# A change to a kernel

A Trainium2 kernel in Tile for eight cores. Each change is traced through the code before it is run; then its result is given, and at the end why.

## The reference

~~~python
import numpy as np
import jax
import jax.numpy as jnp
def _softmax(x, axis=-1):
    return jax.nn.softmax(x, axis=axis)
def _gelu(x):
    return jax.nn.gelu(x, approximate=True)
def _silu(x):
    return jax.nn.silu(x)
def _sigmoid(x):
    return jax.nn.sigmoid(x)
def _layernorm(x, axis=-1, eps=1e-05):
    m = jnp.mean(x, axis=axis, keepdims=True)
    v = jnp.var(x, axis=axis, keepdims=True)
    return (x - m) / jnp.sqrt(v + eps)
def _scatter_add(tgt, idx, src, axis=0):
    return tgt.at[idx].add(src)
def _segment_sum(src, seg, n):
    return jax.ops.segment_sum(src, seg, n)
kernel_name = 'mk_seq_preln_d1_jaxref_r4_0fe826'
def setup_float32(seed: int=0):
    np.random.seed(seed)
    _w = jnp.asarray
    def _L0_attn_setup():
        import jax, jax.numpy as jnp
        import numpy as np
        N_HEADS = 16
        key = jax.random.key(0)
        ks = jax.random.split(key, 6)
        B, C, E = (2, 512, 256)
        s = 1.0 / np.sqrt(E)
        return {'x': jax.random.normal(ks[0], (B, C, E), jnp.float32), 'Wq': jax.random.normal(ks[1], (E, E), jnp.float32) * s, 'Wk': jax.random.normal(ks[2], (E, E), jnp.float32) * s, 'Wv': jax.random.normal(ks[3], (E, E), jnp.float32) * s, 'Wo': jax.random.normal(ks[4], (E, E), jnp.float32) * s, 'bo': jnp.zeros((E,), jnp.float32)}
    _L0_attn_in = _L0_attn_setup()
    def _L0_ffn_setup():
        import jax, jax.numpy as jnp
        import numpy as np
        BLOCK_SIZE = 32
        FP6_E2M3_MAX = 7.5
        def _build_fp6_e2m3_grid():
            vals = set()
            for bits in range(64):
                s = bits >> 5 & 1
                e = bits >> 3 & 3
                m = bits & 7
                v = m / 8.0 if e == 0 else (1.0 + m / 8.0) * 2.0 ** (e - 1)
                vals.add(-v if s else v)
            return np.array(sorted(vals), dtype=np.float32)
        _GRID = jnp.asarray(_build_fp6_e2m3_grid())
        def _nearest_on_grid(x, grid):
            idx = jnp.clip(jnp.searchsorted(grid, x), 0, grid.shape[0] - 1)
            idx_lo = jnp.maximum(idx - 1, 0)
            v_hi = grid[idx]
            v_lo = grid[idx_lo]
            return jnp.where(jnp.abs(x - v_lo) <= jnp.abs(x - v_hi), v_lo, v_hi)
        def _mx_quantize(t, eps=1e-30):
            rows, K = t.shape
            blocks = t.reshape(rows, K // BLOCK_SIZE, BLOCK_SIZE)
            scales = jnp.maximum(jnp.max(jnp.abs(blocks), axis=-1) / FP6_E2M3_MAX, eps)
            q = _nearest_on_grid(blocks / scales[..., None], _GRID)
            return (q, scales)
        key = jax.random.key(0)
        k1, k2, k3 = jax.random.split(key, 3)
        x = jax.random.normal(k1, (8, 2048, 256), dtype=jnp.float32)
        weight = jax.random.normal(k2, (256, 256), dtype=jnp.float32) * 0.02
        bias = jax.random.normal(k3, (256,), dtype=jnp.float32) * 0.02
        return {'x': x, 'weight': weight, 'bias': bias}
    _L0_ffn_in = _L0_ffn_setup()
    _d = {'L0_attn_x': _L0_attn_in['x'], 'L0_attn_Wq': _L0_attn_in['Wq'], 'L0_attn_Wk': _L0_attn_in['Wk'], 'L0_attn_Wv': _L0_attn_in['Wv'], 'L0_attn_Wo': _L0_attn_in['Wo'], 'L0_attn_bo': _L0_attn_in['bo'], 'L0_ffn_weight': _L0_ffn_in['weight'], 'L0_ffn_bias': _L0_ffn_in['bias']}
    _x0 = _d['L0_attn_x']
    _d['L0_attn_x'] = jax.random.normal(jax.random.fold_in(jax.random.key(0), 1), (4, 2048, 256), dtype=_x0.dtype)
    del _x0
    return _d
def reference_float32(L0_attn_x, L0_attn_Wq, L0_attn_Wk, L0_attn_Wv, L0_attn_Wo, L0_attn_bo, L0_ffn_weight, L0_ffn_bias):
    def _L0_attn_ref(x, Wq, Wk, Wv, Wo, bo):
        import jax, jax.numpy as jnp
        import numpy as np
        N_HEADS = 16
        B, C, E = x.shape
        H = N_HEADS
        D = E // H
        q = (x @ Wq).reshape(B, C, H, D).transpose(0, 2, 1, 3)
        k = (x @ Wk).reshape(B, C, H, D).transpose(0, 2, 1, 3)
        v = (x @ Wv).reshape(B, C, H, D).transpose(0, 2, 1, 3)
        scores = jnp.einsum('bhqd,bhkd->bhqk', q, k)
        causal = jnp.tril(jnp.ones((C, C), dtype=bool))
        scores = jnp.where(causal, scores, -jnp.inf)
        attn = jax.nn.softmax(scores / jnp.sqrt(jnp.float32(E)), axis=-1)
        ctx = jnp.einsum('bhqk,bhkd->bhqd', attn, v)
        ctx = ctx.transpose(0, 2, 1, 3).reshape(B, C, E)
        return ctx @ Wo + bo
    def _L0_ffn_ref(x, weight, bias):
        import jax, jax.numpy as jnp
        import numpy as np
        BLOCK_SIZE = 32
        FP6_E2M3_MAX = 7.5
        def _build_fp6_e2m3_grid():
            vals = set()
            for bits in range(64):
                s = bits >> 5 & 1
                e = bits >> 3 & 3
                m = bits & 7
                v = m / 8.0 if e == 0 else (1.0 + m / 8.0) * 2.0 ** (e - 1)
                vals.add(-v if s else v)
            return np.array(sorted(vals), dtype=np.float32)
        _GRID = jnp.asarray(_build_fp6_e2m3_grid())
        def _nearest_on_grid(x, grid):
            idx = jnp.clip(jnp.searchsorted(grid, x), 0, grid.shape[0] - 1)
            idx_lo = jnp.maximum(idx - 1, 0)
            v_hi = grid[idx]
            v_lo = grid[idx_lo]
            return jnp.where(jnp.abs(x - v_lo) <= jnp.abs(x - v_hi), v_lo, v_hi)
        def _mx_quantize(t, eps=1e-30):
            rows, K = t.shape
            blocks = t.reshape(rows, K // BLOCK_SIZE, BLOCK_SIZE)
            scales = jnp.maximum(jnp.max(jnp.abs(blocks), axis=-1) / FP6_E2M3_MAX, eps)
            q = _nearest_on_grid(blocks / scales[..., None], _GRID)
            return (q, scales)
        batch_shape = x.shape[:-1]
        in_features = x.shape[-1]
        x2 = x.astype(jnp.float32).reshape(-1, in_features)
        w2 = weight.astype(jnp.float32)
        xq, xs = _mx_quantize(x2)
        wq, ws = _mx_quantize(w2)
        xd = (xq * xs[..., None]).reshape(x2.shape)
        wd = (wq * ws[..., None]).reshape(w2.shape)
        out = xd @ wd.T + bias
        return out.reshape(*batch_shape, -1)
    x = L0_attn_x
    x = x + _L0_attn_ref(_layernorm(x, axis=-1), L0_attn_Wq, L0_attn_Wk, L0_attn_Wv, L0_attn_Wo, L0_attn_bo)
    x = x + _L0_ffn_ref(_layernorm(x, axis=-1), L0_ffn_weight, L0_ffn_bias)
    return x
_drawn_inputs = setup_float32
def setup_float32(seed=0):
    import zlib
    import numpy as np
    out = dict(_drawn_inputs(seed))
    spreads = {'L0_attn_bo': (0.0, 0.1)}
    factors = {'L0_ffn_bias': 2.938}
    for name, (base, spread) in spreads.items():
        noise = np.random.default_rng([zlib.crc32(name.encode()), seed]).standard_normal(out[name].shape)
        drawn = base * np.exp(spread * noise) if base else spread * noise
        out[name] = jnp.asarray(drawn.astype(out[name].dtype))
    for name, factor in factors.items():
        out[name] = (out[name] * factor).astype(out[name].dtype)
    return out
def setup_inputs():
    return {k: jnp.asarray(v).astype(jnp.bfloat16) for k, v in setup_float32(0).items()}
def reference(**inputs):
    out = reference_float32(**{k: v.astype(jnp.float32) for k, v in inputs.items()})
    return jax.tree.map(lambda v: v.astype(jnp.bfloat16), out)
~~~

## The kernel

This version passes the check below. Parts that the changes do not touch are left out, as marked.

~~~python
from concourse import mybir
import concourse.bass as bass
from concourse.kernels.custom_comms.mesh import tile_mesh_allgather_device
A = mybir.AluOpType
F = mybir.dt.float32
B = mybir.dt.bfloat16
I = mybir.dt.int32
AF = mybir.ActivationFunctionType
X = mybir.AxisListType.X
ET = mybir.EngineType
GROUPS = [list(range(8))]
NT = 16
EPS = 1e-5
VW = 18
CHUNKS = [[0, 1], [2, 3], [4, 5], [6], [7]]
LAG = 3
PE_PART = "pe"
NWARM = 8
SUM_MIN, SUM_MAX = 1e-18, 1e18
def input_shard_spec():
    return {"L0_attn_x": (("core_a", "core_b"), None, None)}
def kernel(tc, ins, outs):
# ... lines 23 to 27 left out
    with (
        tc.sbuf_pool(name="cst", bufs=1) as cp,
        tc.psum_pool(name="ps", bufs=1) as pp,
    ):
        wk = tc.sbuf_pool(name="wk", bufs=2)
# ... lines 33 to 35 left out
        xall = cp.tile([128, NT, 256], B, name="xall")
        xv = x[0].rearrange("(t r) e -> r t e", r=128)
        w = {n: cp.tile([128, 2, 258 if n == "o" else 256], B, name="w" + n) for n in "qkvo"}
        wfs = cp.tile([128, 2, 256], B, name="wfs")
# ... lines 40 to 48 left out
        bo1 = cp.tile([128, 1, 258], B, name="bo1")
        nc.vector.memset(bo1[:], 0.0)
        nc.sync.dma_start(out=bo1[0:1, 0, 0:256], in_=bo[:].rearrange("(o n) -> o n", o=1))
        bf1 = cp.tile([128, 1, 256], B, name="bf1")
        nc.vector.memset(bf1[:], 0.0)
        nc.sync.dma_start(out=bf1[0:1, 0], in_=bf[:].rearrange("(o n) -> o n", o=1))
        par = nc.sync.snap(nc.sync.partition_id() % 2)
        qpar = nc.tensor.snap(nc.tensor.partition_id() % 2)
        mpar = nc.gpsimd.snap(nc.gpsimd.partition_id() % 2)
        xq = cp.tile([128, 8, 256], B, name="xq")
        xqv = x[0].rearrange("(u i h) e -> i h u e", u=8, h=2)
        nc.sync.dma_start(out=xq[:], in_=xqv[:, bass.ds(par, 1), :, :])
        scratch = cp.tile([128, 512], B, name="scratch")
        nc.vector.memset(scratch[:], 0.0)
        ident = cp.tile([128, 128], B, name="ident")
        nc.gpsimd.memset(ident[:], 0.0)
        nc.gpsimd.affine_select(out=ident[:], in_=ident[:], compare_op=A.not_equal, fill=1.0, base=0,
                                pattern=[[-1, 128]], channel_multiplier=1)
        pm = cp.tile([128, 2], F, name="pm")
        it = cp.tile([128, 1], I, name="it")
# ... lines 69 to 72 left out
        epsc = cp.tile([128, 1], F, name="epsc")
        nc.vector.memset(epsc[:], EPS)
        tri = cp.tile([128, 2, 64], B, name="tri")
# ... lines 76 to 78 left out
        mask = cp.tile([128, 64], B, name="mask")
        nc.gpsimd.tensor_copy(mask[:], tri[:, bass.ds(mpar, 1), :].rearrange("p o q -> p (o q)"))
        ones = cp.tile([128, 128], B, name="ones")
        nc.gpsimd.memset(ones[:], 0.0)
        nc.gpsimd.memset(ones[0:1, :], 1.0)
        vaug = cp.tile([128, NT, 16, VW], B, name="vaug")
        nc.gpsimd.memset(vaug[:, 0:4, :, 16:18], 1.0)
        phs = []
        for i in range(6):
            ph = cp.tile([128, 2, 2, 2, 128], B, name=f"ph{i}")
# ... lines 89 to 91 left out
        xnT = cp.tile([128, 2, NT * 128], B, name="xnT")
        kT = cp.tile([128, 2, NT * 128], B, name="kT")
        qT = cp.tile([128, 2, 2, 1024], B, name="qT")
        xT2 = xnT[:].rearrange("p e (i h) -> p e i h", h=2)
        def stats(g):
            st = wp.tile([128, 4, 6], F, name="st")
            mv = wp.tile([128, 4, 2], F, name="mv", bufs=3)
            for i in range(4):
                nc.vector.bn_stats(st[:, i], xall[:, 4 * g + i])
            for i in range(4):
                nc.vector.bn_aggr(mv[:, i], st[:, i])
            return mv
        def normed(g, mv, rs):
            xn = wp.tile([128, 4, 256], B, name="xn")
            for i in range(4):
                nc.vector.tensor_scalar(xn[:, i], xall[:, 4 * g + i], mv[:, i, 0:1], rs[:, i : i + 1],
                                        op0=A.subtract, op1=A.mult)
            return xn
        def transposed(g, xn):
            tp = pp.tile([128, 2, 512], B, name="tp", tag="m", bufs=1)
            for i in range(4):
                for e in range(2):
                    nc.tensor.transpose(tp[:, e, 128 * i : 128 * i + 128],
                                        xn[:, i, 128 * e : 128 * e + 128], ident[:])
            return tp
        def k_mm(g, m, ps):
            cs = slice(512 * g, 512 * g + 512)
            for e in range(2):
                nc.tensor.matmul(ps, lhsT=w["k"][:, e, 128 * m : 128 * m + 128], rhs=xnT[:, e, cs],
                                 start=e == 0, stop=e == 1)
        def q_mm(g, m, ps):
            for e in range(2):
                nc.tensor.matmul(ps, lhsT=w["q"][:, e, 128 * m : 128 * m + 128],
                                 rhs=xT2[:, e, 256 * g : 256 * g + 256, bass.ds(qpar, 1)], start=e == 0, stop=e == 1)
        def q_evac(g, hp, ms, ps):
            nc.vector.tensor_scalar(qT[:, hp, ms, 256 * g : 256 * g + 256], ps, pm[:, hp : hp + 1], None, op0=A.mult)
        def v_mm(g, t2, ps):
            for i in range(2):
                t = 4 * g + 2 * t2 + i
                for e in range(2):
                    nc.tensor.matmul(ps[:, i], lhsT=xnT[:, e, 128 * t : 128 * t + 128], rhs=w["v"][:, e],
                                     start=e == 0, stop=e == 1)
        def v_evac(g, t2, ps):
            t = 4 * g + 2 * t2
            nc.vector.tensor_copy(vaug[:, t : t + 2, :, 0:16], ps.rearrange("p t (h d) -> p t h d", d=16))
        def first_stage():
            cs = slice(0, 512)
            warm = pp.tile([128, 512], F, name="warm", tag="s", bufs=3)
            for i in range(NWARM):
                nc.tensor.matmul(warm[:], lhsT=scratch[:, 0:128], rhs=scratch[:], start=True, stop=True)
            st = wp.tile([128, 4, 6], F, name="st")
            mv = wp.tile([128, 4, 2], F, name="mv", bufs=3)
            rss = [wp.tile([128, 2], F, name=f"rs0_{j}") for j in range(2)]
            def root(j):
                for i in (2 * j, 2 * j + 1):
                    nc.vector.bn_aggr(mv[:, i], st[:, i])
                nc.scalar.activation(rss[j][:], mv[:, 2 * j : 2 * j + 2, 1], AF.Sqrt, bias=epsc[:])
            xns = [wp.tile([128, 256], B, name=f"xn0_{i}", bufs=1) for i in range(4)]
            def norm(i):
                nc.vector.tensor_scalar(xns[i][:], xall[:, i], mv[:, i, 0:1], rss[i // 2][:, i % 2 : i % 2 + 1],
                                        op0=A.subtract, op1=A.mult)
# ... lines 153 to 159 left out
            dummy = wp.tile([128, 1], F, name="dummy")
# ... lines 161 to 166 left out
            tps = [pp.tile([128, 512], B, name="tp0", tag=t, bufs=1) for t in ("m", "ctx")]
            for i in range(4):
                for e in range(2):
                    nc.tensor.transpose(tps[e][:, 128 * i : 128 * i + 128], xns[i][:, 128 * e : 128 * e + 128], ident[:])
            nc.vector.tensor_copy(xnT[:, 0, cs], tps[0][:])
            nc.scalar.copy(xnT[:, 1, cs], tps[1][:])
            psk = pp.tile([128, 512], F, name="psk0", tag="s", bufs=3)
            k_mm(0, 0, psk[:])
            nc.scalar.copy(kT[:, 0, cs], psk[:])
            psq = pp.tile([128, 256], F, name="psq0", tag="s", bufs=3)
            q_mm(0, 0, psq[:])
            st = wp.tile([128, 4, 6], F, name="st")
            mv1 = wp.tile([128, 4, 2], F, name="mv", bufs=3)
# ... lines 180 to 188 left out
        def second_stage(mv):
            psk = pp.tile([128, 512], F, name="psk1", tag="m", bufs=1)
            k_mm(0, 1, psk[:])
            psq = pp.tile([128, 256], F, name="psq1", tag="ctx", bufs=1)
            q_mm(0, 1, psq[:])
            vh, t = newton_start(mv[:, :, 1], 4)
            rs = wp.tile([128, 4], F, name="rs")
# ... lines 196 to 200 left out
            psv = [pp.tile([128, 2, 256], F, name="psv0", tag=t, bufs=1) for t in ("m", "ctx")]
# ... lines 202 to 208 left out
        def newton_start(var, n):
            vh = wp.tile([128, n], F, name=f"rs_v{n}")
            nc.vector.tensor_scalar(vh[:], var, 1.0, EPS, op0=A.mult, op1=A.add)
            t = wp.tile([128, n], I, name=f"rs_t{n}")
            nc.vector.tensor_single_scalar(t[:], vh[:].bitcast(I), 1, op=A.logical_shift_right)
            nc.vector.tensor_scalar(t[:], t[:], -1.0, 1597463007.0, op0=A.mult, op1=A.add)
            return vh, t
        def newton_end(y, vh, t, n):
            cur = t[:].bitcast(F)
            for i in range(2):
                a = wp.tile([128, n], F, name=f"rs_a{n}")
                nc.gpsimd.tensor_tensor(a[:], cur, cur, op=A.mult)
                nc.gpsimd.tensor_tensor(a[:], a[:], vh[:], op=A.mult)
                nc.gpsimd.tensor_scalar(a[:], a[:], -0.5, 1.5, op0=A.mult, op1=A.add)
                nc.gpsimd.tensor_tensor(y, cur, a[:], op=A.mult)
                cur = y
        def stage_in(g):
            st = wp.tile([128, 4, 6], F, name="st")
            mv = wp.tile([128, 4, 2], F, name="mv", bufs=3)
# ... lines 228 to 233 left out
            rs = wp.tile([128, 4], F, name="rs")
# ... lines 235 to 240 left out
        def project_in(g, xn):
# ... lines 242 to 246 left out
            psq = pp.tile([128, 2, 256], F, name="psq", tag="m", bufs=1)
# ... lines 248 to 250 left out
            qr = wp.tile([128, 2, 256], B, name="qr")
            nc.vector.tensor_copy(qr[:], psq[:])
            for hp in range(2):
                (nc.vector if g == 1 else nc.gpsimd).tensor_scalar(
                    qT[:, hp, :, 256 * g : 256 * g + 256], qr[:], pm[:, hp : hp + 1], 0.0, op0=A.mult, op1=A.add)
            scored.add(("q", g))
            for m in range(2):
                yield PE_PART
                ps = pp.tile([128, 512], F, name="psk", tag="m", bufs=1)
# ... lines 260 to 263 left out
            for t2 in range(2):
                yield PE_PART
                ps = pp.tile([128, 2, 256], F, name="psv", tag="m", bufs=1)
# ... lines 267 to 273 left out
        def pool_done(ns):
            pool_free[0] = max(pool_free[0], clock[0]) + ns
            return pool_free[0] - clock[0] + 800
        def blocks(v):
            return v.rearrange("p (b k) -> p b k", k=32)
        def scales(v, n, tag):
            bm = wp.tile([128, 8 * n], F, name=f"{tag}bm{n}")
            nc.vector.tensor_reduce(bm[:], blocks(v), axis=X, op=A.max, apply_absolute_value=True)
            return bm
        def quantize(eng, v, n, bm, rs, rs75, xd, tag):
            for _ in quantized(eng, v, n, bm, rs, rs75, xd, tag):
                pass
        def quantized(eng, v, n, bm, rs, rs75, xd, tag):
            sc = wp.tile([128, 8 * n], F, name=f"{tag}sc{n}")
            ri = wp.tile([128, 8 * n], F, name=f"{tag}ri{n}")
            if rs is None:
                nc.vector.tensor_scalar(sc[:], bm[:], 1.0 / 7.5, 1e-30, op0=A.mult, op1=A.max)
                nc.vector.reciprocal(ri[:], sc[:])
            else:
                for i in range(n):
                    cs = slice(8 * i, 8 * i + 8)
# ... lines 295 to 299 left out
            t = wp.tile([128, 256 * n], F, name=f"{tag}t{n}")
# ... lines 301 to 303 left out
            c = wp.tile([128, 256 * n], F, name=f"{tag}c{n}")
            nc.vector.tensor_single_scalar(c[:].bitcast(I), t[:].bitcast(I), 0x7F800000, op=A.bitwise_and)
            nc.vector.tensor_scalar(c[:], c[:], 1.0, 1.5 * 2.0**20, op0=A.max, op1=A.mult)
            u = wp.tile([128, 256 * n], F, name=f"{tag}u{n}")
# ... lines 308 to 311 left out
        wdT = cp.tile([128, 2, 256], B, name="wdT")
        def stage_w():
            wv = wp.tile([128, 512], F, name="wv")
            nc.gpsimd.tensor_copy(wv[:], wfs[:].rearrange("p m n -> p (m n)"))
            yield pool_done(1500), False, False, 2800, 0
            wd = wp.tile([128, 512], B, name="wd")
# ... lines 318 to 320 left out
            tp = pp.tile([128, 2, 2, 128], B, name="tpw", tag="m", bufs=1)
            for m in range(2):
                for e in range(2):
                    nc.tensor.transpose(tp[:, e, m], wd[:, 256 * m + 128 * e : 256 * m + 128 * e + 128], ident[:])
            yield 0, True, True, 400, 0
            nc.vector.tensor_copy(wdT[:].rearrange("p e (m n) -> p e m n", m=2), tp[:])
            scored.add("wd")
        every = cp.tile([128, 8, 8, 256], B, name="every")
        oh = out.rearrange("n (u i h) e -> u h i n e", u=8, h=2)
        ov = out.rearrange("n (u i h) e -> u i n (h e)", u=8, h=2)
        ctxs = [cp.tile([128, 256], B, name=f"ctxs{i}") for i in range(8)]
        def ctx_T(us, es, cT):
            n = len(us)
            tp = pp.tile([128, len(es), n, 128], B, name=f"tpc{n}", tag="m", bufs=1)
            for j, e in enumerate(es):
                for i, u in enumerate(us):
                    nc.tensor.transpose(tp[:, j, i], ctxs[u][:, 128 * e : 128 * e + 128], ident[:])
            return lambda: nc.vector.tensor_copy(
                cT[:, es[0] : es[-1] + 1].rearrange("p e (n q) -> p e n q", n=n), tp[:])
        def project(ps, i, lhs, wt, bias):
            for e in range(2):
                nc.tensor.matmul(ps[:, i], lhsT=lhs[:, e, 128 * i : 128 * i + 128], rhs=wt[:, e, 0:256],
                                 start=e == 0, stop=False)
            nc.tensor.matmul(ps[:, i], lhsT=ones[:], rhs=bias[:, 0, 0:256], start=False, stop=True)
        def projected(n, lhs, wt, bias, cost):
            yield PE_PART
            ps = pp.tile([128, n, 256], F, name=f"pso{n}", tag="m", bufs=1)
            for i in range(n):
                if i:
                    yield 0, True, True, 0, 640
                    yield PE_PART
                project(ps, i, lhs, wt, bias)
            yield 0, True, True, cost, 0
            return ps
        def post_in(us, ps):
            n = len(us)
            x1 = wp.tile([128, n, 256], F, name=f"x1_{n}", bufs=3)
            nc.vector.tensor_tensor(x1[:], ps[:], xq[:, us[0] : us[-1] + 1], op=A.add)
            st = wp.tile([128, n, 6], F, name=f"st2_{n}")
            mv = wp.tile([128, n, 2], F, name=f"mv2_{n}")
            for i in range(n):
                nc.vector.bn_stats(st[:, i], x1[:, i])
            for i in range(n):
                nc.vector.bn_aggr(mv[:, i], st[:, i])
            return x1, mv
        def centred(x1, mv, n):
            xc = wp.tile([128, 256 * n], F, name=f"xc{n}")
            for i in range(n):
                nc.vector.tensor_scalar(xc[:, 256 * i : 256 * i + 256], x1[:, i], mv[:, i, 0:1], None,
                                        op0=A.subtract)
            return xc, scales(xc[:], n, "qx")
        def post_out(us, xd, x1):
            n = len(us)
            yield PE_PART
            tp = pp.tile([128, 2, n, 128], B, name=f"tpx{n}", tag="m", bufs=1)
            for i in range(n):
                for e in range(2):
                    nc.tensor.transpose(tp[:, e, i], xd[:, 256 * i + 128 * e : 256 * i + 128 * e + 128], ident[:])
            yield 0, True, True, 200 * n, 640
            xT = wp.tile([128, 2, n * 128], B, name=f"xT{n}")
            nc.vector.tensor_copy(xT[:].rearrange("p e (n q) -> p e n q", n=n), tp[:])
            ps = yield from projected(n, xT, wdT, bf1, 400 * n)
            mine = wp.tile([128, n, 256], B, name=f"mine{n}")
            nc.vector.tensor_tensor(mine[:], ps[:], x1[:], op=A.add)
            send(us, mine)
        def send(us, mine):
            for i, u in enumerate(us):
                tile_mesh_allgather_device(tc, every[:, u], mine[:, i], "R p f -> S p R f", replica_groups=GROUPS)
                nc.sync.dma_start(out=ov[u], in_=every[:, u].rearrange("p (n h) e -> p n (h e)", h=2))
        def post(us):
# ... lines 391 to 394 left out
            cT = wp.tile([128, 2, n * 128], B, name=f"cT{n}")
# ... lines 396 to 400 left out
            rs = wp.tile([128, 2, n], F, name=f"rs2_{n}")
# ... lines 402 to 406 left out
            xc, bm = centred(x1, mv, n)
            yield 600 + pool_done(2400) - (800 if n == 1 else 1800), False, False, 600 + 500 * n, 0
            xd = wp.tile([128, 256 * n], B, name=f"xd{n}")
            parts = quantized(nc.vector, xc[:], n, bm, rs[:, 0], rs[:, 1], xd[:], "qx")
# ... lines 411 to 418 left out
        cT_tail = cp.tile([128, 2, 128], B, name="cT_tail")
        xqa = cp.tile([128, 1, 258], B, name="xqa")
        def stage_m():
            nc.gpsimd.tensor_copy(xqa[:, 0, 0:256], xq[:, 7])
            for i, (t, p, n) in enumerate(((w["o"], 128, 2), (bo1, 1, 1), (xqa, 128, 1))):
                sm = wp.tile([p, n], F, name=f"mean_s{i}")
                t = t[0:p]
                nc.vector.tensor_reduce(sm[:], t[:, :, 0:256], axis=X, op=A.add)
                nc.gpsimd.tensor_scalar(sm[:], sm[:], -1.0 / 256, 0.0, op0=A.mult, op1=A.add)
                nc.gpsimd.tensor_copy(t[:, :, 256], sm[:])
                hi = wp.tile([p, n], F, name=f"mean_h{i}")
                nc.gpsimd.tensor_copy(hi[:], t[:, :, 256])
                nc.gpsimd.tensor_tensor(t[:, :, 257], sm[:], hi[:], op=A.subtract)
                yield pool_done(1200), False, False, 800, 0
        def tail_mm(px, lhsT, rhs, last=False):
            nc.tensor.matmul(px[:, 0:257], lhsT=lhsT, rhs=rhs[:, 0:257], start=False, stop=False,
                             skip_group_check=True)
            nc.tensor.matmul(px[:, 256:257], lhsT=lhsT, rhs=rhs[:, 257:258], start=False, stop=last,
                             skip_group_check=True)
        def tail_a(us):
            yield PE_PART
            copy = ctx_T(us, (0,), cT_tail)
            yield 0, True, True, 200, 0
            copy()
            yield 0, False, False, 0, 900
            yield PE_PART
            px = ctx_of["px"]
            tail_mm(px, ident[:], xqa[:, 0])
            tail_mm(px, ones[:], bo1[:, 0])
            tail_mm(px, cT_tail[:, 0], w["o"][:, 0])
        def tail_b(us):
            dummy = wp.tile([128, 1], F, name="dummy")
            nc.scalar.activation(dummy[:], epsc[:], AF.Sqrt)
            ctx_T(us, (1,), cT_tail)()
            px = ctx_of["px"]
            tail_mm(px, cT_tail[:, 1], w["o"][:, 1], last=True)
            nm = wp.tile([128, 1], F, name="nm")
            last_ok()
            xc = wp.tile([128, 256], F, name="xc1")
            nc.vector.tensor_copy(nm[:], px[:, 256:257])
            nc.vector.tensor_scalar(xc[:], px[:, 0:256], px[:, 256:257], None, op0=A.add)
            sq = wp.tile([128, 256], F, name="sq")
            sd = wp.tile([128, 3], F, name="sd")
            nc.scalar.activation(sq[:], px[:, 0:256], AF.Square, bias=nm[:], accum_out=sd[:, 0:1])
            nc.scalar.activation(sd[:, 1:2], sd[:, 0:1], AF.Sqrt, bias=epsc[:], scale=1.0 / 256)
            x1 = wp.tile([128, 1, 256], F, name="x1_1", bufs=3)
            nc.scalar.copy(x1[:, 0], px[:, 0:256])
            bm = scales(xc[:], 1, "qx")
            nc.vector.tensor_single_scalar(bm[:], bm[:], 1.0 / 7.5, op=A.mult)
            sc = wp.tile([128, 8], F, name="qxsc1")
            nc.vector.scalar_tensor_tensor(sc[:], in0=sd[:, 1:2].broadcast_to([128, 8]), scalar=1e-30, in1=bm[:],
                                           op0=A.mult, op1=A.max)
            ri = wp.tile([128, 8], F, name="qxri1")
            nc.vector.reciprocal(ri[:], sc[:])
            t = wp.tile([128, 256], F, name="qxt1")
            nc.vector.tensor_tensor(blocks(t[:]), blocks(xc[:]), ri[:].unsqueeze(2).broadcast_to([128, 8, 32]),
                                    op=A.mult)
            rs = wp.tile([128, 1], F, name="rs_tail")
            nc.vector.reciprocal(rs[:], sd[:, 1:2])
            c = wp.tile([128, 256], F, name="qxc1")
            nc.vector.tensor_single_scalar(c[:].bitcast(I), t[:].bitcast(I), 0x7F800000, op=A.bitwise_and)
            nc.vector.tensor_scalar(sc[:], sc[:], rs[:], None, op0=A.mult)
            nc.vector.tensor_scalar(c[:], c[:], 1.0, 1.5 * 2.0**20, op0=A.max, op1=A.mult)
            u = wp.tile([128, 256], F, name="qxu1")
            xd = wp.tile([128, 256], B, name="xd1")
            ps = pp.tile([128, 256], F, name="psf_tail", tag="m", bufs=1)
            sides = (slice(0, 128), slice(128, 256))
            for cs in sides:
                nc.tensor.matmul(ps[:, cs], lhsT=ones[:], rhs=bf1[:, 0, cs], start=True, stop=False,
                                 skip_group_check=True)
            xT = wp.tile([128, 2, 128], B, name="xT1")
            parts = ((nc.vector, 0, 8),)
            for op in (A.add, A.subtract):
                for eng, b0, b1 in parts:
                    cs = slice(32 * b0, 32 * b1)
                    eng.tensor_tensor(u[:, cs], (t if op == A.add else u)[:, cs], c[:, cs], op=op)
            for eng, b0, b1 in ((nc.vector, 0, 4), (nc.vector, 4, 8)):
                cs = slice(32 * b0, 32 * b1)
                eng.tensor_tensor(blocks(xd[:, cs]), blocks(u[:, cs]),
                                  sc[:, b0:b1].unsqueeze(2).broadcast_to([128, b1 - b0, 32]), op=A.mult)
            count_ok()
            for e in range(2):
                tp = pp.tile([128, 128], B, name="tpx_tail", tag="s", bufs=3)
                nc.tensor.transpose(tp[:], xd[:, 128 * e : 128 * e + 128], ident[:])
                (nc.scalar.copy if e == 0 else nc.vector.tensor_copy)(xT[:, e], tp[:])
            mine = wp.tile([128, 1, 256], B, name="mine1")
            for e, cs in ((0, sides[0]), (0, sides[1]), (1, sides[0]), (1, sides[1])):
                nc.tensor.matmul(ps[:, cs], lhsT=xT[:, e], rhs=wdT[:, e, cs], start=False, stop=e == 1,
                                 skip_group_check=True)
            for cs in sides:
                nc.vector.tensor_tensor(mine[:, 0, cs], ps[:, cs], x1[:, 0, cs], op=A.add)
            halves = [slice(0, 64), slice(64, 128)]
            with tc.collective(replica_groups=GROUPS, shared_outs=[every[rows, 7] for rows in halves], sems=2) as cc:
                for rows, sem in zip(halves, cc.sems):
                    cc.remote_dma_broadcast_einops(every[rows, 7], mine[rows, 0], remote_sem=sem,
                                                   repeat="R p f -> S p R f")
                for rows, sem in zip(halves, cc.sems):
                    cc.wait_inc(sem, 16, acquire=[every[rows, 7]])
            for rows, eng in zip(halves, (nc.sync, nc.sync)):
                eng.dma_start(out=ov[7, rows], in_=every[rows, 7].rearrange("p (n h) e -> p n (h e)", h=2))
            yield 0, True, False, 0, 0
        rounds = []
        for c, qts in enumerate(CHUNKS):
            nq = len(qts)
            for m in range(2):
                hc = 128 * nq
                pieces = [("half", hc)]
                for hp in range(2):
                    full = []
                    for t in range(2 * qts[-1] + 1):
                        f = min(q for q in qts if 2 * q >= t)
                        full.append(("full", 128 * (qts[-1] + 1 - f), hp, t, f))
                    pieces += sorted(full, key=lambda s: -s[1] if c < len(CHUNKS) - 1 else -s[3])
                if c < len(CHUNKS) - 1 and (c or m == 0):
                    pieces = pieces[1:] + pieces[:1]
                cur = []
                n0 = len(rounds)
                for p in pieces + [None]:
                    if p is None or sum(q[1] for q in cur) + p[1] > 512:
                        rounds.append(dict(c=c, m=m, qts=qts, pieces=cur, cols=sum(q[1] for q in cur)))
                        cur = []
                    cur.append(p)
                rounds[n0]["first"] = True
                rounds[-1]["last"] = True
        phc = [0]
        def emit_S(rd):
            m, qts = rd["m"], rd["qts"]
            rd["S"] = [pp.tile([128, 2, 512], F, name="S", tag="s", bufs=3) for _ in range(2)]
            mm, col = [], 0
            for p in rd["pieces"]:
                if p[0] == "half":
                    for hp in range(2):
                        for q in qts:
                            mm.append((hp, 2 * q + 1, col, 128 * q + 64, 64))
                            col += 64
                else:
                    _, n, hp, t, f = p
                    mm.append((hp, t, col, 128 * f, n))
                    col += n
            for hp, t, col, q0, n, s in [p + (s,) for p in mm for s in range(4)]:
                nc.tensor.matmul(
                    rd["S"][s // 2][:, s % 2, col : col + n],
                    lhsT=kT[32 * s : 32 * s + 32, m, 128 * t : 128 * t + 128],
                    rhs=qT[32 * s : 32 * s + 32, hp, m, q0 : q0 + n],
                    start=True, stop=True, skip_group_check=True)
        def runs(rd):
            out, col = [], 0
            for p in rd["pieces"]:
                if p[0] == "half" or not out or out[-1][0] == "half":
                    out.append([p[0], col, 0])
                out[-1][2] += p[1]
                col += p[1]
            return out
        def emit_exp(rd):
            nq = len(rd["qts"])
            rd["P"], rd["H"] = [], []
            for pr in range(2):
                S = rd["S"][pr]
                rd["P"].append(wp.tile([128, 2, 512], B, name="P", bufs=10))
                for kind, c0, n in runs(rd):
                    if kind == "half":
                        rd["H"].append(phs[phc[0] % len(phs)])
                        phc[0] += 1
                        nc.scalar.activation(
                            rd["H"][pr][:, :, :, 0:nq, 64:128],
                            S[:, :, c0 : c0 + n].rearrange("p s (h q k) -> p s h q k", h=2, q=nq),
                            AF.Exp, scale=1.0 / 16.0)
                    else:
                        nc.scalar.activation(rd["P"][pr][:, :, c0 : c0 + n], S[:, :, c0 : c0 + n],
                                             AF.Exp, scale=1.0 / 16.0)
        def emit_masks(rd):
            eng = nc.vector if rd["c"] else nc.gpsimd
            nq = len(rd["qts"])
            for pr in range(2):
                col = 0
                for p in rd["pieces"]:
                    if p[0] == "half":
                        for s in range(2):
                            pv = rd["H"][pr][:, s, :, 0:nq, 64:128]
                            eng.tensor_tensor(
                                pv, pv, mask[:].unsqueeze(1).unsqueeze(1).broadcast_to([128, 2, nq, 64]), op=A.mult)
                    elif p[3] == 2 * p[4]:
                        pv = rd["P"][pr][:, :, col : col + 64]
                        nc.vector.tensor_tensor(pv, pv, mask[:].unsqueeze(1).broadcast_to([128, 2, 64]), op=A.mult)
                    col += p[1]
        ctx_of = {}
        def emit_PV(rd):
            c, m, qts = rd["c"], rd["m"], rd["qts"]
            nq = len(qts)
            first, last = rd.get("first", False), rd.get("last", False)
            if first:
                tail = c == len(CHUNKS) - 1 and m == 1
                t = pp.tile([128, 136 * nq + (258 if tail else 0)], F, name="ctx", tag="ctx", bufs=1)
                ctx_of[0] = t[:, 0 : 136 * nq].rearrange("p (n h d) -> p n h d", h=8, d=17)
                if tail:
                    ctx_of["px"] = t[:, 136 * nq :]
            ctx = ctx_of[0]
            todo = []
            for s in range(4):
                col = 0
                for p in rd["pieces"]:
                    if p[0] == "half":
                        for hp in range(2):
                            for i, q in enumerate(qts):
                                todo.append((i, 2 * s + hp, 2 * q + 1, rd["H"][s // 2][:, s % 2, hp, i, :]))
                    else:
                        for k in range(p[1] // 128):
                            lhsT = rd["P"][s // 2][:, s % 2, col + 128 * k : col + 128 * k + 128]
                            todo.append((p[4] - qts[0] + k, 2 * s + p[2], p[3], lhsT))
                    col += p[1]
            for i, hh, t, lhsT in todo:
                nc.tensor.matmul(ctx[:, i, hh, :], lhsT=lhsT, rhs=vaug[:, t, 8 * m + hh, 0:17],
                                 start=first, stop=last, skip_group_check=True)
                first = False
            if last:
                ri = ris[:, qts[0] : qts[-1] + 1, m]
                nc.vector.reciprocal(ri, ctx[:, :, :, 16])
                for i, q in enumerate(qts):
                    nc.vector.tensor_tensor(
                        ctxs[q][:, 128 * m : 128 * m + 128].rearrange("p (h d) -> p h d", d=16), ctx[:, i, :, 0:16],
                        ri[:, i].unsqueeze(2).broadcast_to([128, 8, 16]), op=A.mult)
                if c == len(CHUNKS) - 1:
                    if m == 0:
                        bg.append(Bg(early_ok()))
                    bg.append(Bg((tail_b if m else tail_a)(qts)))
                elif m == 1:
                    bg.append(Bg(post(qts)))
        ris = cp.tile([128, 8, 2, 8], F, name="ris")
        okp = cp.tile([128, 2], F, name="okp")
        okb = cp.tile([128, 16], B, name="okb")
        ok_all = cp.tile([128, 8, 16], B, name="ok_all")
        ok_sum = cp.tile([1, 1], I, name="ok_sum")
        ones_c = cp.tile([128, 1], B, name="ones_c")
        def sums_ok(eng, ri, out, n):
            ge = wp.tile([128, n], F, name=f"ok_ge{n}")
            eng.tensor_single_scalar(ge[:], ri, SUM_MIN, op=A.is_ge)
            le = wp.tile([128, n], F, name=f"ok_le{n}")
            eng.tensor_single_scalar(le[:], ri, SUM_MAX, op=A.is_le)
            eng.tensor_tensor(ge[:], ge[:], le[:], op=A.mult)
            nc.vector.tensor_reduce(out, ge[:], axis=X, op=A.min)
        def early_ok():
            nc.gpsimd.memset(ones_c[:], 1.0)
            sums_ok(nc.gpsimd, ris[:].rearrange("p u m h -> p (u m h)")[:, 0:120], okp[:, 0:1], 120)
            yield 0, False, False, 0, 0
        def last_ok():
            sums_ok(nc.gpsimd, ris[:, 7, 1, :], okp[:, 1:2], 8)
            nc.gpsimd.tensor_tensor(okb[:], okp[:, 0:1].broadcast_to([128, 16]), okp[:, 1:2].broadcast_to([128, 16]),
                                    op=A.mult)
            tile_mesh_allgather_device(tc, ok_all[:], okb[:], "R p f -> S p R f", replica_groups=GROUPS)
        def count_ok():
            ps = pp.tile([1, 8], F, name="ps_ok", tag="s", bufs=3)
            nc.tensor.matmul(ps[:], lhsT=ones_c[:], rhs=ok_all[:, :, 0], start=True, stop=True)
            sm = wp.tile([1, 1], F, name="ok_s")
            nc.vector.tensor_reduce(sm[:], ps[:], axis=X, op=A.add)
            nc.vector.tensor_copy(ok_sum[:], sm[:])
        def shifted():
            nonlocal wp
            with tc.sbuf_pool(name="slow", bufs=1) as sp:
                wp = sp
                kall = sp.tile([128, 2049], I, name="kall")
                nc.gpsimd.iota(kall[:], pattern=[[1, 2049]], base=-1, channel_multiplier=0)
                kp = sp.tile([128, 2048], F, name="kp")
                nc.gpsimd.tensor_copy(kp[:], kall[:, bass.ds(1 - mpar, 2048)])
                tok_i = sp.tile([128, 1], I, name="tok_i")
                nc.gpsimd.iota(tok_i[:], pattern=[[0, 1]], base=0, channel_multiplier=2)
                tok = sp.tile([128, 1], F, name="tok")
                nc.vector.tensor_copy(tok[:], tok_i[:])
                mines = sp.tile([128, 8, 256], B, name="mines")
                with tc.For_i(0, 8) as u:
                    hide = sp.tile([128, 2048], F, name="hide")
                    nc.vector.tensor_scalar(hide[:], kp[:], tok[:], -1e30, op0=A.is_gt, op1=A.mult)
                    cs = sp.tile([128, 256], B, name="slow_ctx")
                    with tc.For_i(0, 4) as hm:
                        qs = sp.tile([128, 1, 128], B, name="slow_q")
                        m, hp = hm % 2, hm // 2
                        nc.vector.tensor_copy(qs[:], qT[:].rearrange("p a b n -> p (a b) n")[:, bass.ds(hm, 1),
                                                                                            bass.ds(u * 128, 128)])
                        ks = sp.tile([128, 1, 2048], B, name="slow_k")
                        nc.vector.tensor_copy(ks[:], kT[:, bass.ds(hm % 2, 1), :])
                        for sl in range(4):
                            rows = slice(32 * sl, 32 * sl + 32)
                            S = sp.tile([128, 2048], F, name="slow_S", bufs=2)
                            for j in range(2):
                                ps = pp.tile([128, 1024], F, name="slow_ps", tag="s", bufs=3)
                                for k in range(2):
                                    c0 = 1024 * j + 512 * k
                                    nc.tensor.matmul(ps[:, 512 * k : 512 * k + 512],
                                                     lhsT=qs[rows, 0, :],
                                                     rhs=ks[rows, 0, c0 : c0 + 512], start=True, stop=True)
                                nc.vector.tensor_tensor(S[:, 1024 * j : 1024 * j + 1024], ps[:],
                                                        hide[:, 1024 * j : 1024 * j + 1024], op=A.add)
                            mx = sp.tile([128, 1], F, name="slow_mx")
                            nc.vector.tensor_reduce(mx[:], S[:], axis=X, op=A.max)
                            nc.vector.tensor_single_scalar(mx[:], mx[:], -1.0 / 16.0, op=A.mult)
                            P = sp.tile([128, 2048], B, name="slow_P", bufs=2)
                            nc.scalar.activation(P[:], S[:], AF.Exp, bias=mx[:], scale=1.0 / 16.0)
                            tp = pp.tile([128, 2048], B, name="slow_tp", tag="s", bufs=3)
                            for t in range(NT):
                                nc.tensor.transpose(tp[:, 128 * t : 128 * t + 128], P[:, 128 * t : 128 * t + 128],
                                                    ident[:])
                            PT = sp.tile([128, 2048], B, name="slow_PT", bufs=2)
                            nc.vector.tensor_copy(PT[:], tp[:])
                            ctx = pp.tile([128, 17], F, name="slow_pv", tag="ctx", bufs=1)
                            for t in range(NT):
                                nc.tensor.matmul(ctx[:], lhsT=PT[:, 128 * t : 128 * t + 128], rhs=vaug[:, t, bass.ds(8 * m + 2 * sl + hp, 1), 0:17],
                                                 start=t == 0, stop=t == NT - 1)
                            ri = sp.tile([128, 1], F, name="slow_ri")
                            nc.vector.reciprocal(ri[:], ctx[:, 16:17])
                            nc.vector.tensor_scalar(cs[:, bass.ds(128 * m + 32 * sl + 16 * hp, 16)], ctx[:, 0:16], ri[:], None, op0=A.mult)
                    nc.vector.tensor_single_scalar(tok[:], tok[:], 256.0, op=A.add)
                    def turned(v, name):
                        tp = pp.tile([128, 2, 128], B, name=name + "p", tag="m", bufs=1)
                        for e in range(2):
                            nc.tensor.transpose(tp[:, e], v[:, 128 * e : 128 * e + 128], ident[:])
                        r = sp.tile([128, 2, 128], B, name=name)
                        nc.vector.tensor_copy(r[:], tp[:])
                        return r
                    cT = turned(cs, "slow_cT")
                    ps = pp.tile([128, 1, 256], F, name="slow_po", tag="m", bufs=1)
                    project(ps, 0, cT, w["o"], bo1)
                    x1 = sp.tile([128, 1, 256], F, name="slow_x1")
                    nc.vector.tensor_tensor(x1[:], ps[:], xq[:, bass.ds(u, 1), :], op=A.add)
                    st = sp.tile([128, 6], F, name="slow_st")
                    mv = sp.tile([128, 1, 2], F, name="slow_mv")
                    nc.vector.bn_stats(st[:], x1[:, 0])
                    nc.vector.bn_aggr(mv[:, 0], st[:])
                    rs = sp.tile([128, 2], F, name="slow_rs")
                    vh, tt = newton_start(mv[:, :, 1], 1)
                    newton_end(rs[:, 0:1], vh, tt, 1)
                    nc.vector.tensor_single_scalar(rs[:, 1:2], rs[:, 0:1], 1.0 / 7.5, op=A.mult)
                    xc, bm = centred(x1, mv, 1)
                    xd = sp.tile([128, 256], B, name="slow_xd")
                    quantize(nc.vector, xc[:], 1, bm, rs[:, 0:1], rs[:, 1:2], xd[:], "qx")
                    xT = turned(xd, "slow_xT")
                    ps = pp.tile([128, 1, 256], F, name="slow_po", tag="m", bufs=1)
                    project(ps, 0, xT, wdT, bf1)
                    nc.vector.tensor_tensor(mines[:, bass.ds(u, 1), :], ps[:], x1[:], op=A.add)
                ev = every[:].rearrange("p u r f -> p (u r f)").rearrange("p (r u f) -> p r u f", r=8, u=8)
                tile_mesh_allgather_device(tc, ev.rearrange("p r u f -> p r (u f)"),
                                           mines[:].rearrange("p u f -> p (u f)"), "R p f -> S p R f",
                                           replica_groups=GROUPS)
                for u in range(8):
                    for h in range(2):
                        nc.sync.dma_start(out=oh[u, h],
                                          in_=ev[:, :, u].rearrange("p (n h) f -> p n h f", h=2)[:, :, h, :])
        class Bg:
            def __init__(self, gen):
                self.gen, self.ready, self.bank, self.cost, self.pe, self.half = gen, 0, True, 400, 400, False
        bg = []
        holder = [None]
        def begin(item):
            try:
                got = next(item.gen)
            except StopIteration:
                got = None
                bg.remove(item)
            item.half = got == PE_PART
            if item.half:
                holder[0] = item
            elif got is None:
                holder[0] = None if holder[0] is item else holder[0]
            else:
                delay, item.bank, hold, item.cost, item.pe = got
                item.ready = clock[0] + delay
                holder[0] = item if hold else (None if holder[0] is item else holder[0])
        def step(item):
            begin(item)
            if item.half:
                begin(item)
        credit = [0.0, 0.0]
        def begin_bg(near):
            done, halves = [], []
            while min(credit) > 0:
                for item in sorted(bg, key=lambda i: not i.bank):
                    if (item.ready <= clock[0] and (holder[0] in (None, item) or not item.bank)
                            and item not in done and (item.cost < 1800 or not near)):
                        done.append(item)
                        credit[0] -= item.cost
# ... lines 797 to 800 left out
                        break
                else:
                    break
            return halves
# ... lines 805 to 810 left out
        def finish_holder(but):
            while holder[0] not in (None, but):
                step(holder[0])
        def last_stage(rd):
            return max(max(rd["qts"]) // 2 if p[0] == "half" else p[3] // 4 for p in rd["pieces"])
        def require(what):
            item = stages.get(what[1])
            if what not in scored:
                for i in bg:
                    if i.half:
                        begin(i)
                finish_holder(item)
                while what not in scored:
                    step(item)
        def pv(rd):
            require(("v", last_stage(rd)))
            emit_PV(rd)
        for r, rd in enumerate(rounds):
# ... lines 829 to 838 left out
            if r == 2:
                stages[1] = Bg(second)
                bg.append(stages[1])
            if rd["c"] == 0 and r >= 3:
                begin(stages[1])
                halves = [stages[1]] if stages[1].half else []
            elif rd["c"]:
                for i, n in enumerate((1500 if rd["c"] < 3 else 2000, 800)):
                    credit[i] = min(credit[i] + n * rd["cols"] / 512, n)
                halves = begin_bg(any(q.get("last") for q in rounds[max(r - LAG, 0) : r - LAG + 2]))
# ... lines 849 to 871 left out
~~~

## The check

Each version is built for the chip and then run in the instruction-level simulator with its race detector on. The run must end, and the outputs must be finite and agree with the reference within bounds. A version can fail by a data race, a semaphore race, a deadlock, NaN or inf, wrong values, a read of memory that it has not written, or a refusal by the build. The simulator fills memory that was never written with NaN and refuses most reads of bytes that still belong to an earlier tile. Tile gives a tile its slot at its first write; tiles of one tag take their slots in the order in which the code first writes them, while other ready work may be reordered; a deadlock over slots is found when the kernel is built. The race detector takes semaphore waits and drains, with what follows from them, as order. Queue order serves between TensorE's matmuls and transposes, except in the row-tile case below; on another engine it does not order a compute instruction's write after an earlier compute instruction's read, whatever the distance. It also counts as data races, when nothing orders them, two engines on one PSUM bank and 32-partition quadrant, reads included; two matmuls from different row tiles of one tiling mode into one bank and quadrant; and two Pool instructions in which different Q7 cores both read or both write the same 16 partitions, the cores being counted from each operand's start partition. A wait on an engine's compute instruction covers its earlier compute instructions. Most reads of SBUF or PSUM bytes last written under another tensor's name are refused, padding included.

## Change 1, to the kernel above

~~~diff
--- before.py
+++ after.py
@@ -608,11 +608,16 @@
             first, last = rd.get("first", False), rd.get("last", False)
             if first:
                 tail = c == len(CHUNKS) - 1 and m == 1
-                t = pp.tile([128, 136 * nq + (258 if tail else 0)], F, name="ctx", tag="ctx", bufs=1)
+                t = pp.tile([128, 512], F, name="ctx", tag="ctx", bufs=1)
+                ctx_of["warm"] = t[:, 272:512]
                 ctx_of[0] = t[:, 0 : 136 * nq].rearrange("p (n h d) -> p n h d", h=8, d=17)
                 if tail:
-                    ctx_of["px"] = t[:, 136 * nq :]
+                    ctx_of["px"] = t[:, 136 * nq : 136 * nq + 258]
             ctx = ctx_of[0]
+            if first and c == 0 and m == 0:
+                for _ in range(8):
+                    nc.tensor.matmul(ctx_of["warm"], lhsT=scratch[:, 0:128], rhs=scratch[:, 0:240], start=True,
+                                     stop=True, skip_group_check=True)
             todo = []
             for s in range(4):
                 col = 0
~~~

### Trace

1. The diff has one hunk, inside `emit_PV`.
   - `t = pp.tile([128, 512], F, name="ctx", tag="ctx", bufs=1)` replaces a width of `136 * nq + (258 if tail else 0)`, with tag and bufs kept.
   - `ctx_of["warm"] = t[:, 272:512]` is a new view, made at every `first`.
   - `ctx_of["px"]` gets an explicit end, `136 * nq + 258`.
   - Eight added matmuls write the warm view from `scratch`, under `first and c == 0 and m == 0`.

2. Does the wider tile cost PSUM? 512 fp32 columns are 2048 bytes, one bank. The old widths were 272 (nq=2), 136 (nq=1) and 394 (tail), each padded to one bank. Tag "s" holds `[128, 2, 512]` F, two banks by three bufs, so 6; "m" is 1 and "ctx" is 1. The total stays at 8 of 8 banks.

3. Index checks. For c=0, nq=2, so `ctx_of[0]` is columns 0..271 and warm is 272..511. They are disjoint and in the same bank. In the tail (c=4, m=1, nq=1), ctx is 0..135 and px is 136..393, which is 258 columns as before; `tail_mm` uses `px[:, 0:257]` and `px[:, 256:257]`. There warm would overlap px at 272..393, but the guard `c == 0 and m == 0` means warm is never written in that tile.

4. Operand legality. lhsT is `scratch[:, 0:128]` (K=128, M=128) and rhs is `scratch[:, 0:240]` (N=240). Both are bf16 in SBUF and the output is fp32 in one bank, bytes 1088..2047. `scratch` has 512 columns and is filled by `nc.vector.memset(scratch[:], 0.0)`, from the bufs=1 pool `cp`. The bytes are written under that name before the read, and the products are finite zeros.

5. Do the warm matmuls spoil the accumulation bits? The Trainium skill's PSUM page says that a start matmul clears the bits of the whole bank over the quadrants written, not the data. Each warm matmul clears the bank and sets bits on 272..511. Then the first PV, `start=first`, clears the bank again and sets columns 0..16 of (i, hh). Later PVs have start False: a column's first visit finds a clear bit and overwrites, and subsequent visits add. Sums are unaffected if all warm matmuls precede the first PV.

6. Can a warm matmul slip behind that first PV, since their columns are disjoint? That would clear the bits of a live partial sum. Both are TensorE instructions on one tile in one bank, and bank-level tracking leaves such pairs in queue order. Readiness also points the right way: a warm matmul needs only `scratch` and the slot, while a PV needs that same slot plus P or H and `vaug`. The warm ones are written first and are ready no later. The existing group already relies on its first start matmul staying ahead of start-False matmuls on disjoint columns. Matmuls start and complete in program order. The suspicion closes.

7. Slot order. The first write of this tile moves from the first PV to the first warm matmul, both after `require(("v", ...))` in `pv` and adjacent in code. The order among "ctx" users (`tp0`, `psq1`, `psv0`, then this tile) is therefore unchanged, and the warm matmul waits for the preceding tile's release. It adds no operand that depends on anything later, so no cycle arises. The bodies of `first_stage` and `second_stage` are partly left out, but their position relative to `emit_PV` does not change.

8. Bank conflicts with other engines. The preceding tile's evacuations are accessors that its release waits for, so warm cannot overlap them. `nc.vector.reciprocal(ri, ctx[:, :, :, 16])` waits on the last PV, and a wait covers earlier TensorE instructions, the warm ones included. Row tiles: warm and PV both use K=128, while the K=32 score matmuls write "s" banks only.

9. Unwritten reads. Nothing reads columns 272..511 of the c=0 tile. For later tiles the extra width is never touched, except px, whose bits were cleared by that tile's first PV and whose first `tail_mm` overwrites columns 0..256, as before. The reciprocals and `tensor_tensor` reads stay inside `0 : 136 * nq`.

10. Trip count. `first` is set once per (c, m) by `rounds[n0]["first"]`, and the guard runs before the loop sets `first = False`. The eight matmuls are therefore emitted once; the middle trips (c=2) and last trip (c=4, m=1) emit none. The `shifted` path uses its own `slow_pv`, untouched.

11. Weighing. No fault was found. The riskiest new access is the start=True warm write sharing a bank with the PV accumulation; it is closed by its place ahead of `start=first, stop=last` of the first PV, which re-clears the bank. The forecast is that the version passes.

Verdict before the run: it passes the check (chance of passing: 94 in 100).

### Result

The version passed the check.

## Why change 1 passed

A near version produced NaN or inf:

~~~text
concourse.bass_interp.WorkerFailure: Worker process crashed during simulation: 1 (exit code 1), 2 (exit code 1), 3 (exit code 1), 4 (exit code 1), 5 (exit code 1), 6 (exit code 1), 7 (exit code 1), 8 (exit code 1)
Worker 1 raised bass_rust.NonfiniteError: ris_187 has 8192 nonfinite elements, 50%
(The other workers' errors are in this exception's `raised`, and on stderr.)
~~~

From that version to this one:

~~~diff
--- before.py
+++ after.py
@@ -615,6 +615,6 @@
                     ctx_of["px"] = t[:, 136 * nq : 136 * nq + 258]
             ctx = ctx_of[0]
-            if c == 0 and m == 0:
-                for _ in range(4):
+            if first and c == 0 and m == 0:
+                for _ in range(8):
                     nc.tensor.matmul(ctx_of["warm"], lhsT=scratch[:, 0:128], rhs=scratch[:, 0:240], start=True,
                                      stop=True, skip_group_check=True)
~~~

The risky place is a `start=True` warm matmul in the bank where `ctx` accumulates. The PSUM page gives the deciding rule: such a matmul clears the written bits of the whole 2 KiB bank, and a later matmul without it overwrites. `if first and c == 0 and m == 0:` keeps all eight ahead of the group's first PV, which starts with `start=first` and clears the bank again. Columns 272 to 511 are disjoint from `ctx` (0 to 271).

The near version lacked `first`, so four warm matmuls ran before each PV round of c=0, m=0. By the packing loop those are three rounds: 512 columns for hp 0, 512 for hp 1, then the 256-column half piece alone. Before the third, the bits were cleared, so its 16 matmuls overwrote the sums. `emit_exp` fills only `64:128` of each half tile; columns 0 to 63 must hold zeros (their setup is left out), or the passing version would add to those queries a key block that the half piece never scored for them. Denominators on partitions 0 to 63 then become 0, and `nc.vector.reciprocal(ri, ctx[:, :, :, 16])` gives inf. That fits `ris_187` and 50% (64 of 128 partitions); the count 8192 is half of the 128 * 8 * 16 = 16384 elements of `ri[:, i].unsqueeze(2).broadcast_to([128, 8, 16])`, the operand through which the next `tensor_tensor` reads the reciprocal.

On a chip. No chip run of this version is shown, and a pass in the simulator leaves that open.

The trace in hindsight. Step 5 decided it, with step 10's single emission: the clears all precede the first PV. Recounted: 6+1+1 banks, 272+240=512 columns, px at 136 to 393. Step 6's doubt, a warm matmul slipping behind the PV, is settled for the simulator by the pass; the near run shows what clearing between rounds would do. Step 7 named the left-out `first_stage` and `second_stage` bodies but needed only that `emit_PV` keeps its place.

To carry over. When adding `start=True` matmuls to spare columns of a PSUM bank that accumulates over several rounds, check that none comes between the group's own first start matmul and its last matmul, because the clear covers the whole bank in the written quadrants.
